# A change to a kernel

A Trainium2 kernel in Tile. Each change is traced through the code before it is run; then its result is given, and at the end why.

## The inputs

From the reference program:

~~~python
kernel_name = 'mk_decoder_preln_d1_seqx_r4_9d57a5'
~~~

The reference program's inputs, by name, type and shape:

~~~text
x: float32 [8, 256, 1024]
ctx_4096: float32 [8, 256, 1024]
L0_attn_Win: float32 [128, 1024]
L0_attn_bin: float32 [128]
L0_attn_ln1_w: float32 [4, 128]
L0_attn_ln1_b: float32 [4, 128]
L0_attn_phz_re: float32 [4, 128]
L0_attn_phz_im: float32 [4, 128]
L0_attn_lc_re: float32 [4, 128]
L0_attn_lc_im: float32 [4, 128]
L0_attn_sc_lin: float32 [4, 128]
L0_attn_ln2_w: float32 [4, 128]
L0_attn_ln2_b: float32 [4, 128]
L0_attn_W1: float32 [4, 512, 128]
L0_attn_b1: float32 [4, 512]
L0_attn_W2: float32 [4, 128, 512]
L0_attn_b2: float32 [4, 128]
L0_attn_lnl_w: float32 [128]
L0_attn_lnl_b: float32 [128]
L0_attn_Wout: float32 [1024, 128]
L0_attn_bout: float32 [1024]
L0_xattn_conv_w: float32 [1, 2, 7]
L0_xattn_bn_gamma: float32 [1]
L0_xattn_bn_beta: float32 [1]
L0_ffn_gate_w: float32 [1024, 8]
L0_ffn_expert_w: float32 [8, 1024, 1024]
~~~

## The kernel

This version passes the check below.

~~~python
from contextlib import ExitStack
import concourse.bass as bass
import concourse.tile as tile
from concourse import mybir
from concourse.masks import make_identity
from concourse._compat import with_exitstack
F32 = mybir.dt.float32
U8 = mybir.dt.uint8
I32 = mybir.dt.int32
AF = mybir.ActivationFunctionType
ALU = mybir.AluOpType
AX = mybir.AxisListType
P = 128
B, S, D = 8, 256, 1024
NT = B * S // P
DEPTH, DIM, DFF = 4, 128, 512
NK = D // P
NCH = 4
CT = 512
E = 8
EPS = 1e-5
TOPC = 154
DROP = S - TOPC
TILES = 5
CAP = TILES * P
META = 4
W = META + D
FAR = 1 << 20
SENT = -3.4028234663852886e38
TINY = 1e-30
TAPS = 7
PARTS = 4
GH = B * NK // PARTS
TRIALS = 5
SHARE = -0.2563
REACH = 0.6
SLOPE = 84.0
_COLS = {}
_at = 0
for _name, _n in (
    ("bin", 1), ("ln1_w", DEPTH), ("ln1_b", DEPTH), ("phz_re", DEPTH), ("phz_im", DEPTH),
    ("lc_re", DEPTH), ("lc_im", DEPTH), ("sc_lin", DEPTH), ("ln2_w", DEPTH), ("ln2_b", DEPTH),
    ("b1", DEPTH * 4), ("b2", DEPTH), ("lnl_w", 1), ("lnl_b", 1),
    ("conv_w", 2 * TAPS), ("bn_gamma", 1), ("bn_beta", 1),
):
    _COLS[_name] = (_at, _n)
    _at += _n
NVEC = _at
@with_exitstack
def decoder_kernel(ctx: ExitStack, tc: tile.TileContext, x, x_t, ctx_t, vecs, win_t, w1_t, w2_t, wout_t,
                   bout, gate_w, expert_w, out):
    nc = tc.nc
    const = ctx.enter_context(tc.tile_pool(name="const", bufs=1))
    until_routed = ctx.enter_context(ExitStack())
    xpool = until_routed.enter_context(tc.tile_pool(name="x", bufs=1, side="right"))
    maskp = ctx.enter_context(tc.tile_pool(name="mask", bufs=1))
    psum = ctx.enter_context(tc.tile_pool(name="psum", bufs=2, space=bass.MemoryType.PSUM))
    def ps_tp():
        return psum.tile([P, CT], F32, tag="tp", name="ps_tp", bufs=2)
    def ps_mm():
        return psum.tile([P, CT], F32, tag="mm", name="ps_mm", bufs=4)
    def ps_st():
        return psum.tile([P, CT], F32, tag="st", name="ps_st", bufs=2)
    ident = const.tile([P, P], F32, name="ident")
    make_identity(nc, ident)
    ones = const.tile([P, P], F32, name="ones")
    nc.gpsimd.memset(ones, 1.0)
    mean_w = const.tile([P, 1], F32, name="mean_w")
    nc.gpsimd.memset(mean_w, 1.0 / DIM)
    root = const.tile([P, NT // NCH], F32, name="minus_half")
    nc.gpsimd.memset(root, -0.5)
    center = const.tile([P, P], F32, name="center")
    nc.vector.tensor_scalar(center, ident, 1.0 / DIM, None, ALU.subtract)
    eps_t = const.tile([P, 1], F32, name="eps_t")
    nc.gpsimd.memset(eps_t, EPS)
    upper = const.tile([P, P], F32, name="upper")
    nc.gpsimd.memset(upper, 1.0)
    nc.gpsimd.affine_select(out=upper, in_=upper, pattern=[[1, P]], compare_op=ALU.is_gt, fill=0.0,
                            base=0, channel_multiplier=-1)
    def numbered(name, pattern, n, base=0, step=1):
        i = const.tile([P, n], I32, name=f"{name}_i")
        nc.gpsimd.iota(i, pattern=pattern, base=base, channel_multiplier=step)
        f = const.tile([P, n], F32, name=name)
        nc.gpsimd.tensor_copy(f, i)
        return f
    token = numbered("token", [[P, NT]], NT)
    myslot = numbered("myslot", [[P, E * TILES]], E * TILES)
    ebase = numbered("ebase", [[CAP, E]], E, step=0)
    spare = numbered("spare", [[1, 1]], 1, base=B * S)
    dram = ctx.enter_context(tc.tile_pool(name="dram", bufs=1, space=bass.MemoryType.DRAM))
    slots = dram.tile([E * CAP, W], F32, name="slots")
    normed_rows = dram.tile([B * S, D], F32, name="normed_rows")
    vec = const.tile([P, NVEC], F32, name="vec")
    nc.scalar.dma_start(out=vec, in_=vecs)
    gw = const.tile([P, NK, E], F32, name="gw")
    nc.scalar.dma_start(out=gw, in_=gate_w)
    bo = const.tile([P, D], F32, name="bo")
    nc.vector.memset(bo, 0.0)
    nc.scalar.dma_start(out=bo[0:1, :], in_=bout)
    def col(name, i=0):
        at, n = _COLS[name]
        return vec[:, at + i : at + i + 1]
    def cols(name):
        at, n = _COLS[name]
        return vec[:, at : at + n]
    xt = [xpool.tile([P, D], F32, tag=f"x{i}", name=f"x{i}") for i in range(NT)]
    zero = const.tile([P, W // 4], F32, name="zero")
    nc.gpsimd.memset(zero, 0.0)
    fills = []
    def after(ins, others, reason):
        for o in others:
            tc.add_manual_dep(ins, o.name, mybir.DependencyInfo(
                mybir.DependencyClass.Sync, mybir.DependencyReason.DATA), reason=reason)
    mask = maskp.tile([P, B, NK, S], U8, name="mask")
    def token_stats(pool, tiles):
        n = len(tiles)
        mv = pool.tile([P, n, 2], F32, tag="ts_mv", name="ts_mv", bufs=2)
        for q, t in enumerate(tiles):
            st = pool.tile([P, 2, 6], F32, tag="ts_st", name="ts_st", bufs=4)
            for g in range(2):
                nc.vector.bn_stats(st[:, g, :], t[:, g * CT : (g + 1) * CT])
            nc.vector.bn_aggr(mv[:, q, :], st)
        sd = pool.tile([P, n], F32, tag="ts_sd", name="ts_sd", bufs=2)
        nc.scalar.activation(sd, mv[:, :, 1], AF.Sqrt, bias=eps_t)
        rs = pool.tile([P, n], F32, tag="ts_rs", name="ts_rs", bufs=2)
        nc.vector.reciprocal(rs, sd)
        nm = pool.tile([P, n], F32, tag="ts_nm", name="ts_nm", bufs=2)
        nc.vector.scalar_tensor_tensor(nm, mv[:, :, 0], -1.0, rs, ALU.mult, ALU.mult)
        return rs, nm
    with ExitStack() as early:
        tkp = early.enter_context(tc.tile_pool(name="topk", bufs=1))
        with ExitStack() as dec:
            wp = dec.enter_context(tc.tile_pool(name="wdec", bufs=1))
            w1 = wp.tile([P, DEPTH, DFF], F32, name="w1")
            w2 = wp.tile([P, DEPTH, DFF // P, DIM], F32, name="w2")
            wo = wp.tile([P, D], F32, name="wo")
            b1 = wp.tile([P, DEPTH * 4], F32, name="b1f")
            shift = wp.tile([P, DEPTH + 1], F32, name="shift")
            def over_features(rb, rs):
                for q in range(4):
                    nc.tensor.transpose(rb[:, q * P : (q + 1) * P],
                                        rs[:, q : q + 1].to_broadcast([P, P]), ident)
            tabp = dec.enter_context(tc.tile_pool(name="tab", bufs=1))
            turn = tabp.tile([P, DEPTH, 2, S], F32, name="turn")
            turn_s = tabp.tile([P, DEPTH, 2, S], F32, name="turn_s")
            cosT, sinT = turn[:, :, 0, :], turn[:, :, 1, :]
            decay = tabp.tile([P, DEPTH], F32, name="decay")
            init_a = tabp.tile([P, DEPTH], F32, name="init_a")
            init_b = tabp.tile([P, DEPTH], F32, name="init_b")
            front = dec.enter_context(ExitStack())
            fp = front.enter_context(tc.tile_pool(name="front", bufs=2))
            win = fp.tile([P, NK, DIM], F32, name="win", bufs=1)
            nc.sync.dma_start(out=win, in_=win_t)
            xts = []
            for c in range(NCH):
                ts = []
                for g in range(2):
                    t = fp.tile([P, 4, CT], F32, tag="xT", name="xT", bufs=3)
                    nc.sync.dma_start(out=t, in_=x_t[c, :, 4 * g : 4 * g + 4, :])
                    ts.append(t)
                for i in range(4 * c, 4 * c + 4):
                    nc.scalar.dma_start(out=xt[i], in_=x[i * P : (i + 1) * P, :])
                xts.append(ts)
            nc.sync.dma_start(out=w1, in_=w1_t)
            nc.sync.dma_start(out=w2, in_=w2_t)
            nc.sync.dma_start(out=wo, in_=wout_t)
            with tc.tile_pool(name="tabtmp", bufs=1) as tt:
                def small(name):
                    return tt.tile([P, DEPTH], F32, tag=name, name=name)
                v = nc.vector
                pr, pi = cols("phz_re"), cols("phz_im")
                m0, m1, mg = small("m0"), small("m1"), small("mg")
                v.scalar_tensor_tensor(m0, pr, -1.0, pr, ALU.mult, ALU.max)
                v.scalar_tensor_tensor(m1, pi, -1.0, pi, ALU.mult, ALU.max)
                v.tensor_tensor(mg, m0, m1, ALU.max)
                some, none = small("some"), small("none")
                v.tensor_scalar(some, mg, TINY, None, ALU.is_ge)
                v.tensor_scalar(none, mg, TINY, None, ALU.is_lt)
                ms, inv = small("ms"), small("inv")
                v.tensor_scalar(ms, mg, TINY, None, ALU.max)
                v.reciprocal(inv, ms)
                v.tensor_tensor(inv, inv, some, ALU.mult)
                a, b = small("a"), small("b")
                v.tensor_tensor(a, pr, inv, ALU.mult)
                v.tensor_tensor(a, a, none, ALU.add)
                v.tensor_tensor(b, pi, inv, ALU.mult)
                n2, bb = small("n2"), small("bb")
                v.tensor_tensor(n2, a, a, ALU.mult)
                v.tensor_tensor(bb, b, b, ALU.mult)
                v.tensor_tensor(n2, n2, bb, ALU.add)
                n1, r0, r1 = small("n1"), small("r0"), small("r1")
                nc.scalar.activation(n1, n2, AF.Sqrt)
                v.reciprocal(r0, n1)
                v.tensor_tensor(r1, r0, r0, ALU.mult)
                v.tensor_tensor(r1, r1, n2, ALU.mult)
                v.tensor_scalar(r1, r1, -0.5, 1.5, ALU.mult, ALU.add)
                v.tensor_tensor(r1, r1, r0, ALU.mult)
                ur, ui = small("ur"), small("ui")
                v.tensor_tensor(ur, a, r1, ALU.mult)
                v.tensor_tensor(ui, b, r1, ALU.mult)
                mod = small("mod")
                v.tensor_tensor(mod, n2, r1, ALU.mult)
                v.tensor_tensor(mod, mod, mg, ALU.mult)
                nc.scalar.activation(decay, mod, AF.Tanh)
                lr, li, scl = cols("lc_re"), cols("lc_im"), cols("sc_lin")
                t0, t1 = small("t0"), small("t1")
                v.tensor_tensor(t0, lr, ur, ALU.mult)
                v.tensor_tensor(t1, li, ui, ALU.mult)
                v.tensor_tensor(t0, t0, t1, ALU.subtract)
                v.tensor_tensor(init_a, t0, scl, ALU.mult)
                t2, t3 = small("t2"), small("t3")
                v.tensor_tensor(t2, lr, ui, ALU.mult)
                v.tensor_tensor(t3, li, ur, ALU.mult)
                v.tensor_tensor(t2, t2, t3, ALU.add)
                v.scalar_tensor_tensor(init_b, t2, -1.0, scl, ALU.mult, ALU.mult)
                g = nc.gpsimd
                g.memset(cosT[:, :, 0:1], 1.0)
                g.memset(sinT[:, :, 0:1], 0.0)
                pc, ps = ur, ui
                n = 1
                while n < S:
                    lo, hi = slice(0, n), slice(n, 2 * n)
                    cb = pc.unsqueeze(2).to_broadcast([P, DEPTH, n])
                    sb = ps.unsqueeze(2).to_broadcast([P, DEPTH, n])
                    ta = tt.tile([P, DEPTH, S // 2], F32, tag="ta", name="ta", bufs=1)
                    tb = tt.tile([P, DEPTH, S // 2], F32, tag="tb", name="tb", bufs=1)
                    g.tensor_tensor(cosT[:, :, hi], cosT[:, :, lo], cb, ALU.mult)
                    g.tensor_tensor(ta[:, :, lo], sinT[:, :, lo], sb, ALU.mult)
                    g.tensor_tensor(cosT[:, :, hi], cosT[:, :, hi], ta[:, :, lo], ALU.subtract)
                    g.tensor_tensor(sinT[:, :, hi], sinT[:, :, lo], cb, ALU.mult)
                    g.tensor_tensor(tb[:, :, lo], cosT[:, :, lo], sb, ALU.mult)
                    g.tensor_tensor(sinT[:, :, hi], sinT[:, :, hi], tb[:, :, lo], ALU.add)
                    n *= 2
                    if n < S:
                        nc_, ns_ = small(f"pc{n}"), small(f"ps{n}")
                        q0 = small(f"pq{n}")
                        g.tensor_tensor(nc_, pc, pc, ALU.mult)
                        g.tensor_tensor(q0, ps, ps, ALU.mult)
                        g.tensor_tensor(nc_, nc_, q0, ALU.subtract)
                        g.tensor_tensor(ns_, pc, ps, ALU.mult)
                        g.tensor_tensor(ns_, ns_, ns_, ALU.add)
                        pc, ps = nc_, ns_
                for l in range(DEPTH):
                    g.tensor_scalar(turn_s[:, l], turn[:, l], col("sc_lin", l), None, ALU.mult)
            v = nc.vector
            off = fp.tile([P, NK], F32, name="off", bufs=1)
            v.tensor_reduce(off, win, AX.X, ALU.add)
            v.tensor_scalar(off, off, 1.0 / DIM, None, ALU.mult)
            v.tensor_tensor(win, win, off.unsqueeze(2).to_broadcast([P, NK, DIM]), ALU.subtract)
            om = ps_st()
            for k in range(NK):
                nc.tensor.matmul(out=om[:, 0:DIM], lhsT=ones, rhs=win[:, k, :], start=(k == 0),
                                 stop=(k == NK - 1))
            omm = fp.tile([P, DIM], F32, name="omm", bufs=1)
            v.tensor_scalar(omm, om[:, 0:DIM], 1.0 / D, None, ALU.mult)
            v.tensor_tensor(win, win, omm.unsqueeze(1).to_broadcast([P, NK, DIM]), ALU.subtract)
            bp = ps_st()
            nc.tensor.matmul(out=bp[:, 0:1], lhsT=center, rhs=col("bin"), start=True, stop=True)
            v.tensor_copy(shift[:, 0:1], bp[:, 0:1])
            h = []
            for c in range(NCH):
                mv = fp.tile([P, 4, 2], F32, tag="mv", name="mv")
                for q in range(4):
                    st = fp.tile([P, 2, 6], F32, tag="st", name="st", bufs=4)
                    for g in range(2):
                        v.bn_stats(st[:, g, :], xt[4 * c + q][:, g * CT : (g + 1) * CT])
                    v.bn_aggr(mv[:, q, :], st)
                ve = fp.tile([P, 4], F32, tag="ve0", name="ve0")
                v.tensor_scalar(ve, mv[:, :, 1], EPS, None, ALU.add)
                rs = fp.tile([P, 4], F32, tag="rs0", name="rs0")
                nc.gpsimd.tensor_tensor(rs, ve, root, ALU.pow)
                rb = ps_st()
                over_features(rb, rs)
                rbs = fp.tile([P, CT], F32, tag="rbs", name="rbs", bufs=1)
                nc.scalar.copy(rbs, rb)
                hps = ps_tp()
                for k in range(NK):
                    nc.tensor.matmul(out=hps, lhsT=win[:, k, :], rhs=xts[c][k // 4][:, k % 4, :],
                                     start=(k == 0), stop=(k == NK - 1))
                h0 = fp.tile([P, CT], F32, tag="h0", name="h0")
                v.tensor_tensor(h0, hps, rbs, ALU.mult)
                h.append(ps_mm())
                nc.tensor.matmul(out=h[c], lhsT=ident, rhs=h0, start=True, stop=True)
            t16 = fp.tile([P, 16], F32, name="t16", bufs=1)
            v.tensor_reduce(t16, w2.rearrange("p l k d -> p (l k) d"), AX.X, ALU.add)
            v.tensor_scalar(t16, t16, 1.0 / DIM, None, ALU.mult)
            for l in range(DEPTH):
                v.tensor_tensor(w2[:, l], w2[:, l], t16[:, 4 * l : 4 * l + 4].unsqueeze(2)
                                .to_broadcast([P, 4, DIM]), ALU.subtract)
            bp = ps_st()
            nc.tensor.matmul(out=bp[:, 0:DEPTH], lhsT=center, rhs=cols("b2"), start=True, stop=True)
            for l in range(DEPTH):
                v.tensor_tensor(shift[:, l + 1 : l + 2], shift[:, l : l + 1], bp[:, l : l + 1], ALU.add)
            bp = ps_st()
            for l in range(DEPTH):
                for f in range(4):
                    j = 4 * l + f
                    nc.tensor.matmul(out=bp[:, j : j + 1], lhsT=w1[:, l, f * P : (f + 1) * P],
                                     rhs=col("ln2_b", l), start=True, stop=True)
            v.tensor_tensor(b1, bp[:, 0 : 4 * DEPTH], cols("b1"), ALU.add)
            for l in range(DEPTH):
                v.tensor_scalar(w1[:, l], w1[:, l], col("ln2_w", l), None, ALU.mult)
            for g in range(2):
                o = slice(g * CT, (g + 1) * CT)
                bp = ps_st()
                nc.tensor.matmul(out=bp[0:1, :], lhsT=col("lnl_b"), rhs=wo[:, o], start=True,
                                 stop=True)
                v.tensor_tensor(bo[0:1, o], bo[0:1, o], bp[0:1, :], ALU.add)
                v.tensor_scalar(wo[:, o], wo[:, o], col("lnl_w"), None, ALU.mult)
            front.close()
            lp = dec.enter_context(tc.tile_pool(name="lay", bufs=2))
            def normed(c, l, tag):
                off = shift[:, l : l + 1]
                sq = lp.tile([P, CT], F32, tag="sq", name="sq")
                nc.scalar.activation(sq, h[c], AF.Square, bias=off)
                st = ps_st()
                for q in range(4):
                    nc.tensor.matmul(out=st[:, q : q + 1], lhsT=sq[:, q * P : (q + 1) * P], rhs=mean_w,
                                     start=True, stop=True)
                ve = lp.tile([P, 4], F32, tag="ve", name="ve", bufs=4)
                nc.vector.tensor_scalar(ve, st[:, 0:4], EPS, None, ALU.add)
                rs = lp.tile([P, 4], F32, tag="rs", name="rs", bufs=4)
                nc.gpsimd.tensor_tensor(rs, ve, root, ALU.pow)
                over_features(st, rs)
                rb = lp.tile([P, CT], F32, tag="rb", name="rb")
                nc.scalar.copy(rb, st)
                y = lp.tile([P, CT], F32, tag=tag, name=tag)
                nc.vector.scalar_tensor_tensor(y, h[c], off, rb, ALU.add, ALU.mult)
                return y
            def both(v, dims):
                return v.unsqueeze(dims).to_broadcast([P, 2, 2, S])
            for l in range(DEPTH):
                for c in range(NCH):
                    y = normed(c, l, "y")
                    s = lp.tile([P, 2, S], F32, tag="s", name="s")
                    nc.scalar.activation(s.rearrange("p a t -> p (a t)"), y, AF.Silu,
                                         bias=col("ln1_b", l), scale=col("ln1_w", l))
                    mi = lp.tile([P, 2, 2, S], F32, tag="mi", name="mi", bufs=2)
                    nc.vector.tensor_tensor(mi, both(s, 1), both(turn_s[:, l], 2), ALU.mult)
                    for a, ini in enumerate((init_a, init_b)):
                        for q in range(2):
                            nc.vector.tensor_tensor_scan(
                                mi[:, a, q, :], decay[:, l : l + 1].to_broadcast([P, S]),
                                mi[:, a, q, :], ini[:, l : l + 1], ALU.mult, ALU.add)
                    nc.vector.tensor_tensor(mi, mi, both(turn[:, l], 2), ALU.mult)
                    for a in range(2):
                        nc.tensor.matmul(out=h[c], lhsT=center,
                                         rhs=mi[:, a].rearrange("p q t -> p (q t)"),
                                         start=False, stop=(a == 1), skip_group_check=True)
                for c in range(NCH):
                    z = normed(c, l, "z")
                    fs = []
                    for f in range(DFF // P):
                        fps = ps_tp()
                        nc.tensor.matmul(out=fps, lhsT=w1[:, l, f * P : (f + 1) * P], rhs=z,
                                         start=True, stop=True)
                        ft = lp.tile([P, CT], F32, tag="f", name="f", bufs=5)
                        nc.scalar.activation(ft, fps, AF.Silu, bias=b1[:, 4 * l + f : 4 * l + f + 1])
                        fs.append(ft)
                    for f, ft in enumerate(fs):
                        nc.tensor.matmul(out=h[c], lhsT=w2[:, l, f, :], rhs=ft, start=False,
                                         stop=(f == DFF // P - 1), skip_group_check=True)
            for c in range(NCH):
                z = normed(c, DEPTH, "z")
                for q in range(4):
                    t = xt[4 * c + q]
                    for g in range(2):
                        o = slice(g * CT, (g + 1) * CT)
                        op = ps_tp()
                        nc.tensor.matmul(out=op, lhsT=z[:, q * P : (q + 1) * P], rhs=wo[:, o],
                                         start=True, stop=False)
                        nc.tensor.matmul(out=op, lhsT=ones, rhs=bo[:, o],
                                         start=False, stop=True)
                        nc.vector.tensor_tensor(t[:, o], t[:, o], op, ALU.add)
        v = nc.vector
        fails = tkp.tile([P, PARTS], F32, name="fails", bufs=1)
        place = tkp.tile([P, 8], F32, name="place", bufs=1)
        for r in range(8):
            nc.gpsimd.memset(place[:, r : r + 1], float(r + 1))
        power = tkp.tile([P, GH], F32, name="power", bufs=1)
        nc.gpsimd.memset(power, 0.5)
        def signs(n):
            return float(S - 2 * n)
        for hb in range(PARTS):
            ctx_h = tkp.tile([P, GH, S], F32, tag="ctx", name="ctx", bufs=2)
            for q in range(GH // 4):
                b, g = divmod(hb * (GH // 4) + q, 2)
                nc.sync.dma_start(out=ctx_h[:, 4 * q : 4 * q + 4, :].rearrange("p j c -> p (j c)"),
                                  in_=ctx_t[b, g])
            def small(name, n=1, dt=F32):
                shape = [P, GH] if n == 1 else [P, GH, n]
                return tkp.tile(shape, dt, tag=f"tk_{name}", name=f"tk_{name}", bufs=2)
            def pair(name, dt=F32):
                return tkp.tile([P, 2, GH], dt, tag=f"tk_{name}", name=f"tk_{name}", bufs=2)
            st = small("st", 6)
            for i in range(GH):
                v.bn_stats(st[:, i, :], ctx_h[:, i, :])
            sd = small("sd")
            v.tensor_scalar(sd, st[:, :, 2], 2.0 / S, TINY, ALU.mult, ALU.add)
            nc.gpsimd.tensor_tensor(sd, sd, power, ALU.pow)
            trial = pair("trial")
            ends = tkp.tile([P, 2, 2, GH], F32, tag="tk_ends", name="tk_ends", bufs=2)
            v.scalar_tensor_tensor(trial[:, 0], sd, -SHARE, st[:, :, 1], ALU.mult, ALU.subtract)
            v.scalar_tensor_tensor(ends[:, 0, 0], sd, REACH, trial[:, 0], ALU.mult, ALU.add)
            v.scalar_tensor_tensor(ends[:, 0, 1], sd, -REACH, trial[:, 0], ALU.mult, ALU.add)
            nc.gpsimd.memset(ends[:, 1, 0], signs(DROP - REACH * SLOPE))
            nc.gpsimd.memset(ends[:, 1, 1], signs(DROP + REACH * SLOPE))
            for n in range(TRIALS - 1):
                for i in range(GH):
                    junk = tkp.tile([P, S], F32, tag="tkj", name="tkj")
                    nc.scalar.activation(junk, ctx_h[:, i, :], AF.Sign, bias=trial[:, 0, i : i + 1],
                                         accum_out=trial[:, 1, i : i + 1])
                is_low, is_high = small("is_low", dt=U8), small("is_high", dt=U8)
                v.tensor_scalar(is_low, trial[:, 1], signs(DROP), None, ALU.is_gt)
                v.tensor_scalar(is_high, trial[:, 1], signs(DROP), None, ALU.is_le)
                for side, which in enumerate((is_low, is_high)):
                    v.copy_predicated(ends[:, :, side], which.unsqueeze(1).to_broadcast([P, 2, GH]),
                                      trial)
                aim = DROP + (3.5 if n == TRIALS - 2 else 2.5)
                wide, r, w = pair("wide"), small("r"), small("w")
                v.tensor_tensor(wide, ends[:, :, 1], ends[:, :, 0], ALU.subtract)
                v.reciprocal(r, wide[:, 1])
                v.scalar_tensor_tensor(w, ends[:, 1, 0], signs(aim), r, ALU.subtract, ALU.mult)
                v.scalar_tensor_tensor(w, w, -1.0, wide[:, 0], ALU.max, ALU.mult)
                trial = pair("trial")
                v.tensor_tensor(trial[:, 0], ends[:, 0, 0], w, ALU.subtract)
            t, up, m8 = small("t"), small("up"), small("m8", 8)
            v.tensor_scalar(t, trial[:, 0], -1.0, None, ALU.mult)
            for i in range(GH):
                hid = tkp.tile([P, S], F32, tag="hid", name="hid")
                v.tensor_scalar(hid, ctx_h[:, i, :], t[:, i : i + 1], 0.0, ALU.is_ge, ALU.add,
                                accum_out=up[:, i : i + 1])
                v.scalar_tensor_tensor(hid, hid, SENT, ctx_h[:, i, :], ALU.mult, ALU.add)
                v.max(m8[:, i, :], hid)
            k, kept, after_, same = small("k"), small("kept"), small("after"), small("same")
            v.tensor_scalar(k, up, -1.0, float(TOPC), ALU.mult, ALU.add)
            oh, prod = small("oh", 8), small("prod", 8)
            v.tensor_tensor(oh, place.unsqueeze(1).to_broadcast([P, GH, 8]),
                            k.unsqueeze(2).to_broadcast([P, GH, 8]), ALU.is_equal)
            v.tensor_tensor(prod, oh, m8, ALU.mult)
            v.tensor_reduce(kept, prod, AX.X, ALU.add)
            next_ = small("next", 7)
            v.tensor_tensor(next_, oh[:, :, 0:7], m8[:, :, 1:8], ALU.mult)
            v.tensor_reduce(after_, next_, AX.X, ALU.add)
            v.tensor_tensor(same, after_, kept, ALU.is_equal)
            v.scalar_tensor_tensor(same, k, 0.5, same, ALU.is_gt, ALU.mult)
            v.scalar_tensor_tensor(t, k, 0.0, t, ALU.is_equal, ALU.mult)
            v.tensor_tensor(t, t, kept, ALU.add)
            v.scalar_tensor_tensor(same, k, 7.5, same, ALU.is_gt, ALU.max)
            v.scalar_tensor_tensor(same, k, -0.5, same, ALU.is_lt, ALU.max)
            v.tensor_reduce(fails[:, hb : hb + 1], same, AX.X, ALU.max)
            for i in range(GH):
                b, j = divmod(hb * GH + i, NK)
                v.tensor_scalar(mask[:, b, j, :], ctx_h[:, i, :], t[:, i : i + 1], None, ALU.is_ge)
        fills.extend(
            nc.sync.dma_start(out=slots[i * P : (i + 1) * P, :].rearrange("p (a w) -> p a w", a=4),
                              in_=zero.unsqueeze(1).to_broadcast([P, 4, W // 4])).ins
            for i in range(E * TILES))
        bad = tkp.tile([P, 1], F32, name="bad", bufs=1)
        v.tensor_reduce(bad, fails, AX.X, ALU.max)
        bp = ps_st()
        nc.tensor.matmul(out=bp[0:1, 0:1], lhsT=bad, rhs=ones[:, 0:1], start=True, stop=True)
        any_ = tkp.tile([1, 1], I32, name="any", bufs=1)
        v.tensor_copy(any_, bp[0:1, 0:1])
        wrong = nc.values_load(any_[0:1, 0:1], min_val=0, max_val=P)
    with tc.If(wrong != 0):
        with tc.tile_pool(name="slow", bufs=2) as tkp:
            for b in range(B):
                for g in range(2):
                    raw = tkp.tile([P, 4, S], F32, tag="raw", name="raw", bufs=1)
                    nc.sync.dma_start(out=raw.rearrange("p j c -> p (j c)"), in_=ctx_t[b, g])
                    t = tkp.tile([P, 4, S], F32, tag="tk", name="tk")
                    nc.scalar.mul(t, raw[:, :, ::-1], -1.0)
                    for j in range(4):
                        w = t[:, j, :]
                        left = DROP
                        while left > 0:
                            m8 = tkp.tile([P, 8], F32, tag="m8", name="m8", bufs=4)
                            nc.vector.max(m8, w)
                            if left < 8:
                                nc.vector.memset(m8[:, left:8], SENT)
                            nc.vector.match_replace(w, m8, w, SENT)
                            left -= 8
                    nc.vector.tensor_scalar(mask[:, b, 4 * g : 4 * g + 4, :], t[:, :, ::-1], SENT,
                                            None, ALU.is_gt)
    rows = until_routed.enter_context(tc.tile_pool(name="rows", bufs=1, side="right"))
    pay = rows.tile([P, NT, W], F32, name="pay")
    ep = ctx.enter_context(tc.tile_pool(name="route", bufs=2))
    with tc.tile_pool(name="xattn", bufs=2) as cp:
        NC = B * NK
        smax = cp.tile([P, 2, B, NK], F32, name="smax", bufs=1)
        ssum = cp.tile([P, 2, B, NK], F32, name="ssum", bufs=1)
        xns = []
        for c in range(NCH):
            tiles = xt[4 * c : 4 * c + 4]
            rs, nm = token_stats(cp, tiles)
            for q, t in enumerate(tiles):
                xn = pay[:, 4 * c + q, META:W]
                nc.scalar.activation(xn, t, AF.Identity, bias=nm[:, q : q + 1],
                                     scale=rs[:, q : q + 1])
                xns.append(xn)
            for b in (2 * c, 2 * c + 1):
                for j in range(0, NK, 2):
                    tp = ps_tp()
                    for jj in range(2):
                        for u in range(2):
                            nc.tensor.transpose(
                                tp[:, jj * S + u * P : jj * S + (u + 1) * P],
                                xns[2 * b + u][:, (j + jj) * P : (j + jj + 1) * P], ident)
                    comb = cp.tile([P, 2, 2, S], F32, tag="comb", name="comb")
                    tv = tp.rearrange("p (j c) -> p j c", j=2)
                    nc.vector.tensor_tensor(comb[:, 0], tv, mask[:, b, j : j + 2, :], ALU.mult)
                    nc.vector.tensor_tensor(comb[:, 1], tv, comb[:, 0], ALU.subtract)
                    nc.vector.tensor_reduce(smax[:, :, b, j : j + 2], comb, AX.X, ALU.max)
                    for st in range(2):
                        for jj in range(2):
                            junk = cp.tile([P, S], F32, tag="junk", name="junk")
                            nc.scalar.activation(
                                junk, comb[:, st, jj, :], AF.Copy,
                                accum_out=ssum[:, st, b, j + jj : j + jj + 1])
        for st, n in ((0, TOPC), (1, DROP)):
            nc.vector.tensor_scalar(ssum[:, st], ssum[:, st], 1.0 / S, S / n, ALU.mult, ALU.mult)
        sh = []
        for base, edge in ((1, 0), (-1, 7)):
            m = cp.tile([P, P], F32, tag=f"sh{edge}", name=f"sh{edge}", bufs=1)
            nc.gpsimd.memset(m, 0.0)
            if base == 1:
                nc.gpsimd.tensor_copy(m[:, 1:P], ident[:, 0 : P - 1])
            else:
                nc.gpsimd.tensor_copy(m[:, 0 : P - 1], ident[:, 1:P])
            nc.gpsimd.memset(m.rearrange("p (g e) -> p g e", e=NK)[:, :, edge : edge + 1], 0.0)
            sh.append(m)
        HALO = TAPS // 2
        rows = []
        for src in (smax, ssum):
            tp = ps_tp()
            nc.tensor.transpose(tp[:, 0:P], src.rearrange("p s b j -> p (s b j)"), ident)
            r = cp.tile([P, P + 2 * HALO], F32, tag="row", name="row")
            nc.vector.tensor_copy(r[:, HALO : HALO + P], tp[:, 0:P])
            hl = ps_st()
            nc.tensor.matmul(out=hl[:, 0:HALO], lhsT=sh[0], rhs=r[:, P : P + HALO],
                             start=True, stop=True)
            nc.vector.tensor_copy(r[:, 0:HALO], hl[:, 0:HALO])
            hr = ps_st()
            nc.tensor.matmul(out=hr[:, 0:HALO], lhsT=sh[1], rhs=r[:, HALO : 2 * HALO],
                             start=True, stop=True)
            nc.vector.tensor_copy(r[:, HALO + P :], hr[:, 0:HALO])
            rows.append(r)
        z = cp.tile([P, P], F32, name="zc", bufs=1)
        for ch in range(2):
            for k in range(TAPS):
                w = col("conv_w", ch * TAPS + k)
                if ch == 0 and k == 0:
                    nc.vector.tensor_scalar(z, rows[0][:, 0:P], w, None, ALU.mult)
                else:
                    nc.vector.scalar_tensor_tensor(z, rows[ch][:, k : k + P], w, z, ALU.mult, ALU.add)
        half = cp.tile([P, P], F32, name="half", bufs=1)
        nc.gpsimd.memset(half, 0.0)
        for st in range(2):
            r = slice(st * NC, (st + 1) * NC)
            nc.gpsimd.memset(half[r, r], 1.0 / (B * D))
        def stream_mean(src):
            one = cp.tile([P, 1], F32, tag="one", name="one")
            nc.vector.tensor_reduce(one, src, AX.X, ALU.add)
            mp = ps_st()
            nc.tensor.matmul(out=mp[:, 0:1], lhsT=half, rhs=one, start=True, stop=True)
            got = cp.tile([P, 1], F32, tag="got", name="got")
            nc.vector.tensor_copy(got, mp[:, 0:1])
            return got
        nc.vector.tensor_scalar(z, z, stream_mean(z), None, ALU.subtract)
        zq = cp.tile([P, P], F32, name="zq", bufs=1)
        nc.vector.tensor_tensor(zq, z, z, ALU.mult)
        sd = cp.tile([P, 1], F32, name="bn_sd", bufs=1)
        nc.scalar.activation(sd, stream_mean(zq), AF.Sqrt, bias=eps_t)
        rsd = cp.tile([P, 1], F32, name="bn_rs", bufs=1)
        nc.vector.reciprocal(rsd, sd)
        nc.vector.tensor_scalar(z, z, rsd, col("bn_gamma"), ALU.mult, ALU.mult)
        nc.vector.tensor_scalar(z, z, col("bn_beta"), 0.0, ALU.add, ALU.max)
        ga = cp.tile([P, P], F32, name="ga", bufs=1)
        nc.scalar.activation(ga, z, AF.Sigmoid)
        tp = ps_tp()
        nc.tensor.transpose(tp[:, 0:P], ga, ident)
        gT = cp.tile([P, 2, B, NK], F32, name="gT", bufs=1)
        nc.vector.tensor_copy(gT.rearrange("p s b j -> p (s b j)"), tp[:, 0:P])
        gd = cp.tile([P, B, NK], F32, name="gd", bufs=1)
        nc.vector.tensor_tensor(gd, gT[:, 0], gT[:, 1], ALU.subtract)
        lg = ep.tile([P, NT, 2 * E], F32, name="lg", bufs=1)
        nc.gpsimd.memset(lg, SENT)
        nc.vector.tensor_copy(pay[:, :, 3], token)
        wover = ep.tile([P, NT, E], F32, name="wover", bufs=1)
        count = ep.tile([P, E], F32, name="count", bufs=1)
        TC = NT // NCH
        def grid(name, bufs=2):
            return ep.tile([P, TC, E], F32, tag=name, name=name, bufs=bufs)
        def over_experts(v):
            return v.unsqueeze(2).to_broadcast([P, TC, E])
        scatters = []
        def route(c, before):
            tiles = xt[TC * c : TC * c + TC]
            rs, nm = token_stats(ep, tiles)
            for q, t in enumerate(tiles):
                i = TC * c + q
                nc.scalar.dma_start(out=out[i * P : (i + 1) * P, :], in_=t)
                xn = pay[:, i, META:W]
                nc.scalar.activation(xn, t, AF.Identity, bias=nm[:, q : q + 1], scale=rs[:, q : q + 1])
                nc.sync.dma_start(out=normed_rows[i * P : (i + 1) * P, :], in_=xn)
                xT = ep.tile([P, D], F32, tag="xTr", name="xTr")
                for g in range(2):
                    tp = ps_mm()
                    for k in range(4):
                        kk = 4 * g + k
                        nc.tensor.transpose(tp[:, k * P : (k + 1) * P],
                                            xn[:, kk * P : (kk + 1) * P], ident)
                    if g == 0:
                        nc.scalar.copy(xT[:, 0:CT], tp)
                    else:
                        nc.vector.tensor_copy(xT[:, CT:D], tp)
                lp_ = ps_st()
                for k in range(NK):
                    nc.tensor.matmul(out=lp_[:, 0:E], lhsT=xT[:, k * P : (k + 1) * P],
                                     rhs=gw[:, k, :], start=(k == 0), stop=(k == NK - 1))
                nc.vector.tensor_copy(lg[:, i, 0:E], lp_[:, 0:E])
            at_c = slice(TC * c, TC * c + TC)
            m8 = ep.tile([P, TC, 8], F32, tag="top8", name="top8")
            left = ep.tile([P, TC, 2 * E], F32, tag="leftover", name="leftover")
            df, wt, sel = grid("df"), grid("wt"), grid("sel")
            for q in range(TC):
                nc.vector.max(m8[:, q, :], lg[:, TC * c + q, 0:E])
            nc.vector.tensor_tensor(df, lg[:, at_c, 0:E], m8[:, :, 0:1].to_broadcast([P, TC, E]),
                                    ALU.subtract)
            nc.scalar.activation(df, df, AF.Exp)
            nc.vector.memset(m8[:, :, 2:8], SENT)
            for q in range(TC):
                nc.vector.match_replace(left[:, q, :], m8[:, q, :], lg[:, TC * c + q, :], SENT)
            nc.vector.tensor_scalar(sel, left[:, :, 0:E], SENT, None, ALU.is_le)
            nc.vector.tensor_tensor(wt, sel, df, ALU.mult)
            tot = ep.tile([P, TC], F32, tag="tot", name="tot")
            nc.vector.tensor_reduce(tot, wt, AX.X, ALU.add)
            nc.vector.reciprocal(tot, tot)
            nc.vector.tensor_tensor(wt, wt, over_experts(tot), ALU.mult)
            rank = ps_st()
            for q in range(TC):
                o = slice(q * E, (q + 1) * E)
                first = before is None
                nc.tensor.matmul(out=rank[:, o], lhsT=upper, rhs=sel[:, q, :], start=True, stop=first)
                if not first:
                    nc.tensor.matmul(out=rank[:, o], lhsT=ones, rhs=before, start=False, stop=True)
                upto = ep.tile([P, E], F32, tag="upto", name="upto", bufs=6)
                if first:
                    nc.vector.tensor_copy(upto, sel[:, q, :])
                else:
                    nc.vector.tensor_tensor(upto, before, sel[:, q, :], ALU.add)
                before = upto
            rank = rank[:, 0 : TC * E].rearrange("p (q e) -> p q e", q=TC)
            over, slot, key = grid("over"), grid("slot"), grid("key")
            nc.vector.tensor_scalar(over, rank, float(CAP), None, ALU.is_ge)
            nc.vector.tensor_tensor(wover[:, at_c, :], wt, over, ALU.mult)
            by_e = ebase.unsqueeze(1).to_broadcast([P, TC, E])
            nc.vector.tensor_tensor(slot, rank, by_e, ALU.add)
            nc.vector.scalar_tensor_tensor(slot, over, float(FAR), slot, ALU.mult, ALU.add)
            nc.vector.tensor_scalar(key, sel, -float(FAR), float(FAR), ALU.mult, ALU.add)
            nc.vector.tensor_tensor(key, key, by_e, ALU.add)
            low = ep.tile([P, TC], F32, tag="low", name="low")
            nc.vector.tensor_reduce(low, key, AX.X, ALU.min)
            isa, isb = grid("isa"), grid("isb")
            nc.vector.tensor_tensor(isa, key, over_experts(low), ALU.is_equal)
            nc.vector.tensor_tensor(isb, sel, isa, ALU.subtract)
            places = []
            for m, (which, what) in enumerate(((isa, slot), (isb, slot), (isa, wt), (isb, wt))):
                prod = grid("prod")
                nc.vector.tensor_tensor(prod, which, what, ALU.mult)
                got = ep.tile([P, TC], F32, tag=f"got{m}", name=f"got{m}")
                nc.vector.tensor_reduce(got, prod, AX.X, ALU.add)
                nc.vector.tensor_copy(pay[:, at_c, (2, None, 0, 1)[m]], got) if m != 1 else None
                if m < 2:
                    at = ep.tile([P, TC], I32, tag=f"at{m}", name=f"at{m}", bufs=NCH)
                    nc.vector.tensor_copy(at, got)
                    places.append(at)
            for q in range(TC):
                for at in places:
                    move = nc.gpsimd.indirect_dma_start(
                        out=slots, out_offset=bass.IndirectOffsetOnAxis(ap=at[:, q : q + 1], axis=0),
                        in_=pay[:, TC * c + q, :], in_offset=None, bounds_check=E * CAP - 1,
                        oob_is_err=False).ins
                    for other in scatters:
                        tc.declare_no_dep(move, other, reason="distinct rows")
                    after(move, fills, "zeroes first")
                    scatters.append(move)
            return before
        before = None
        for b in range(B):
            for g in range(2):
                gate = cp.tile([P, 4, S], F32, tag="gate", name="gate")
                for j in range(4):
                    jj = 4 * g + j
                    nc.vector.tensor_scalar(gate[:, j, :], mask[:, b, jj, :], gd[:, b, jj : jj + 1],
                                            gT[:, 1, b, jj : jj + 1], ALU.mult, ALU.add)
                for u in range(2):
                    i = 2 * b + u
                    o = slice(g * CT, (g + 1) * CT)
                    tp = ps_tp()
                    for j in range(4):
                        nc.tensor.transpose(tp[:, j * P : (j + 1) * P],
                                            gate[:, j, u * P : (u + 1) * P], ident)
                    gx = cp.tile([P, CT], F32, tag="gx", name="gx")
                    nc.vector.tensor_tensor(gx, xns[i][:, o], tp, ALU.mult)
                    nc.gpsimd.tensor_tensor(xt[i][:, o], xt[i][:, o], gx, ALU.add)
            if b % 2:
                before = route(b // 2, before)
        total = ps_st()
        nc.tensor.matmul(out=total[:, 0:E], lhsT=ones, rhs=before, start=True, stop=True)
        nc.vector.tensor_copy(count, total[:, 0:E])
    until_routed.close()
    wpool = ctx.enter_context(tc.tile_pool(name="wexp", bufs=5))
    KH = NK // 2
    sp_ = ctx.enter_context(tc.tile_pool(name="slots", bufs=2))
    def load_weights(e):
        ws = []
        for g in range(2):
            for kh in range(2):
                w = wpool.tile([P, KH, CT], F32, tag="w", name="w")
                nc.sync.dma_start(
                    out=w,
                    in_=expert_w[e, kh * KH * P : (kh + 1) * KH * P, g * CT : (g + 1) * CT].rearrange(
                        "(k p) o -> p k o", p=P))
                ws.append(w)
        return ws
    def transposed(src):
        xT = sp_.tile([P, D], F32, tag="xT", name="xT", bufs=3)
        for g in range(2):
            tp = ps_tp()
            for k in range(4):
                kk = 4 * g + k
                nc.tensor.transpose(tp[:, k * P : (k + 1) * P], src[:, kk * P : (kk + 1) * P], ident)
            if g == 0:
                nc.scalar.copy(xT[:, 0:CT], tp)
            else:
                nc.vector.tensor_copy(xT[:, CT:D], tp)
        return xT
    def through(ws, xT, g):
        op = ps_mm()
        for k in range(NK):
            nc.tensor.matmul(out=op, lhsT=xT[:, k * P : (k + 1) * P],
                             rhs=ws[2 * g + k // KH][:, k % KH, :], start=(k == 0),
                             stop=(k == NK - 1))
        return op
    for e in range(E):
        ws = load_weights(e)
        sl = sp_.tile([P, TILES, W], F32, tag="sl", name="sl")
        fetch = nc.sync.dma_start(out=sl, in_=slots[e * CAP : (e + 1) * CAP, :].rearrange(
            "(t p) w -> p t w", p=P)).ins
        after(fetch, scatters, "rows in slots")
        def small(name, dt=F32):
            return sp_.tile([P, TILES], dt, tag=name, name=name)
        here = myslot[:, e * TILES : (e + 1) * TILES]
        first, wgt, used, to = small("first"), small("wgt"), small("used"), small("to", I32)
        nc.vector.tensor_tensor(first, sl[:, :, 2], here, ALU.is_equal)
        nc.vector.tensor_tensor(wgt, sl[:, :, 0], sl[:, :, 1], ALU.subtract)
        nc.vector.tensor_tensor(wgt, wgt, first, ALU.mult)
        nc.vector.tensor_tensor(wgt, wgt, sl[:, :, 1], ALU.add)
        nc.vector.tensor_scalar(used, myslot[:, 0:TILES], count[:, e : e + 1], None, ALU.is_lt)
        nc.vector.tensor_scalar(first, sl[:, :, 3], spare, None, ALU.subtract)
        nc.vector.tensor_tensor(first, first, used, ALU.mult)
        nc.vector.tensor_scalar(to, first, spare, None, ALU.add)
        for t in range(TILES):
            xT = transposed(sl[:, t, META:W])
            y = sp_.tile([P, D], F32, tag="y", name="y", bufs=3)
            for g in range(2):
                op = through(ws, xT, g)
                o = slice(g * CT, (g + 1) * CT)
                if g == 0:
                    nc.scalar.mul(y[:, o], op, wgt[:, t : t + 1])
                else:
                    nc.vector.tensor_scalar(y[:, o], op, wgt[:, t : t + 1], None, ALU.mult)
            nc.gpsimd.indirect_dma_start(
                out=out, out_offset=bass.IndirectOffsetOnAxis(ap=to[:, t : t + 1], axis=0),
                in_=y, in_offset=None, bounds_check=B * S + P - 1, compute_op=ALU.add)
    most = ep.tile([P, 1], F32, name="most", bufs=1)
    nc.vector.tensor_reduce(most, count, AX.X, ALU.max)
    nc.vector.tensor_scalar(most, most, float(CAP), None, ALU.is_gt)
    some = ep.tile([P, 1], I32, name="some_over", bufs=1)
    nc.vector.tensor_copy(some, most)
    full = nc.values_load(some[0:1, 0:1], min_val=0, max_val=1)
    with tc.If(full != 0):
        with tc.For_i(0, E) as e:
            ws = []
            for g in range(2):
                for kh in range(2):
                    w = wpool.tile([P, KH, CT], F32, tag="w", name="w")
                    nc.sync.dma_start(
                        out=w,
                        in_=expert_w[bass.ds(e, 1), kh * KH * P : (kh + 1) * KH * P,
                                     g * CT : (g + 1) * CT].rearrange("a (k p) o -> p (a k) o", p=P))
                    ws.append(w)
            we = sp_.tile([P, NT], F32, tag="we", name="we")
            nc.vector.tensor_copy(we, wover[:, :, bass.ds(e, 1)].rearrange("p i a -> p (i a)"))
            for i in range(NT):
                xn = sp_.tile([P, D], F32, tag="xn", name="xn")
                nc.sync.dma_start(out=xn, in_=normed_rows[i * P : (i + 1) * P, :])
                xT = transposed(xn)
                y = sp_.tile([P, D], F32, tag="y", name="y", bufs=3)
                nc.scalar.dma_start(out=y, in_=out[i * P : (i + 1) * P, :])
                for g in range(2):
                    op = through(ws, xT, g)
                    o = slice(g * CT, (g + 1) * CT)
                    nc.vector.scalar_tensor_tensor(y[:, o], op, we[:, i : i + 1], y[:, o],
                                                   ALU.mult, ALU.add)
                nc.scalar.dma_start(out=out[i * P : (i + 1) * P, :], in_=y)
def _laid_out(i):
    import numpy as np
    i = {k: np.asarray(v) for k, v in i.items()}
    a = {k[len("L0_attn_"):]: v for k, v in i.items() if k.startswith("L0_attn_")}
    vec = np.empty((P, NVEC), np.float32)
    def put(name, value):
        at, n = _COLS[name]
        vec[:, at : at + n] = value
    for name in ("ln1_w", "ln1_b", "phz_re", "phz_im", "lc_re", "lc_im", "sc_lin", "ln2_w", "ln2_b",
                 "b2"):
        put(name, a[name].T)
    for name in ("bin", "lnl_w", "lnl_b"):
        put(name, a[name][:, None])
    put("b1", a["b1"].reshape(DEPTH * 4, P).T)
    put("conv_w", i["L0_xattn_conv_w"].reshape(1, -1))
    put("bn_gamma", i["L0_xattn_bn_gamma"].reshape(1, 1))
    put("bn_beta", i["L0_xattn_bn_beta"].reshape(1, 1))
    ctx_t = i["ctx_4096"].reshape(B, S, 2, 4, P).transpose(0, 2, 4, 3, 1)
    return {
        "x": i["x"].reshape(B * S, D),
        "x_t": i["x"].reshape(NCH, CT, NK, P).transpose(0, 3, 2, 1),
        "ctx_t": ctx_t.reshape(B, 2, P, 4 * S),
        "vecs": vec,
        "win_t": a["Win"].T.reshape(NK, P, DIM).transpose(1, 0, 2),
        "w1_t": a["W1"].transpose(2, 0, 1),
        "w2_t": a["W2"].reshape(DEPTH, DIM, DFF // P, P).transpose(3, 0, 2, 1),
        "wout_t": a["Wout"].T,
        "bout": a["bout"].reshape(1, D),
        "gate_w": i["L0_ffn_gate_w"].reshape(NK, P, E).transpose(1, 0, 2),
        "expert_w": i["L0_ffn_expert_w"],
    }
def kernel(**inputs):
    import numpy as _np
    import concourse.bacc as _bacc
    import concourse.tile as _tile
    from concourse import mybir as _mybir
    from concourse.bass_utils import run_bass_kernel_spmd as _run
    nc = _bacc.Bacc("TRN2", target_bir_lowering=False, num_devices=1)
    arrays, args = {}, []
    for name, a in _laid_out(inputs).items():
        a = _np.ascontiguousarray(a)
        arrays[f"in_{name}_dram"] = a
        args.append(nc.dram_tensor(f"in_{name}_dram", a.shape, _mybir.dt.from_np(a.dtype), kind="ExternalInput").ap())
    args.append(nc.dram_tensor("out_0_dram", (B * S + P, D), F32, kind="ExternalOutput").ap())
    with _tile.TileContext(nc) as tc:
        decoder_kernel(tc, *args)
    r = _run(nc, [arrays], core_ids=[0])
    return r.results[0]["out_0_dram"][: B * S].reshape(B, S, D)
~~~

## The check

Each version is built for the chip and then run in the instruction-level simulator with its race detector on. The run must end, and the outputs must be finite and agree with the reference within bounds. A version can fail by a data race, a semaphore race, a deadlock, NaN or inf, wrong values, a read of memory that it has not written, or a refusal by the build. The simulator fills memory that was never written with NaN and refuses most reads of bytes that still belong to an earlier tile. Tile gives a tile its slot at its first write; tiles of one tag take their slots in the order in which the code first writes them, while other ready work may be reordered; a deadlock over slots is found when the kernel is built.

## Change 1, to the kernel above

~~~diff
--- before.py
+++ after.py
@@ -104,8 +104,6 @@
         at, n = _COLS[name]
         return vec[:, at : at + n]
     xt = [xpool.tile([P, D], F32, tag=f"x{i}", name=f"x{i}") for i in range(NT)]
-    zero = const.tile([P, W // 4], F32, name="zero")
-    nc.gpsimd.memset(zero, 0.0)
     fills = []
     def after(ins, others, reason):
         for o in others:
@@ -164,7 +162,7 @@
             nc.sync.dma_start(out=w1, in_=w1_t)
             nc.sync.dma_start(out=w2, in_=w2_t)
             nc.sync.dma_start(out=wo, in_=wout_t)
-            with tc.tile_pool(name="tabtmp", bufs=1) as tt:
+            with tc.high_priority(), tc.tile_pool(name="tabtmp", bufs=1) as tt:
                 def small(name):
                     return tt.tile([P, DEPTH], F32, tag=name, name=name)
                 v = nc.vector
@@ -327,6 +325,8 @@
                 y = lp.tile([P, CT], F32, tag=tag, name=tag)
                 nc.vector.scalar_tensor_tensor(y, h[c], off, rb, ALU.add, ALU.mult)
                 return y
+            zero = lp.tile([P, W], F32, name="zero", bufs=1)
+            nc.gpsimd.memset(zero, 0.0)
             def both(v, dims):
                 return v.unsqueeze(dims).to_broadcast([P, 2, 2, S])
             for l in range(DEPTH):
@@ -344,9 +344,13 @@
                                 mi[:, a, q, :], ini[:, l : l + 1], ALU.mult, ALU.add)
                     nc.vector.tensor_tensor(mi, mi, both(turn[:, l], 2), ALU.mult)
                     for a in range(2):
-                        nc.tensor.matmul(out=h[c], lhsT=center,
-                                         rhs=mi[:, a].rearrange("p q t -> p (q t)"),
-                                         start=False, stop=(a == 1), skip_group_check=True)
+                        turned = nc.tensor.matmul(
+                            out=h[c], lhsT=center, rhs=mi[:, a].rearrange("p q t -> p (q t)"),
+                            start=False, stop=(a == 1), skip_group_check=True).ins
+                for i in range(l * E * TILES // DEPTH, (l + 1) * E * TILES // DEPTH):
+                    fill = nc.sync.dma_start(out=slots[i * P : (i + 1) * P, :], in_=zero).ins
+                    after(fill, [turned], "not at the start")
+                    fills.append(fill)
                 for c in range(NCH):
                     z = normed(c, l, "z")
                     fs = []
@@ -452,10 +456,6 @@
             for i in range(GH):
                 b, j = divmod(hb * GH + i, NK)
                 v.tensor_scalar(mask[:, b, j, :], ctx_h[:, i, :], t[:, i : i + 1], None, ALU.is_ge)
-        fills.extend(
-            nc.sync.dma_start(out=slots[i * P : (i + 1) * P, :].rearrange("p (a w) -> p a w", a=4),
-                              in_=zero.unsqueeze(1).to_broadcast([P, 4, W // 4])).ins
-            for i in range(E * TILES))
         bad = tkp.tile([P, 1], F32, name="bad", bufs=1)
         v.tensor_reduce(bad, fails, AX.X, ALU.max)
         bp = ps_st()
~~~

### Trace

1. Hunks in order.
 - Hunk 1 removes `zero` `[P, W // 4]` from `const`, along with its memset.
 - Hunk 2 wraps the `tabtmp` block in `tc.high_priority()`. It touches `turn`, `turn_s`, `decay`, `init_a`, `init_b` and the small tags.
 - Hunk 3 adds `zero` `[P, W]`, `bufs=1`, to pool `lay`, with a GpSimd memset.
 - Hunk 4 names the centre matmul `turned` and adds ten fills of `slots` per layer on SP. Each has a Sync edge to `turned`, and each is appended to `fills`.
 - Hunk 5 removes the 40 old fills after the top-k loop.

2. Space first, because `lay` is alive together with `const`, `x`, `mask`, `topk`, `wdec` and `tab`. Sizes are bytes per partition, padded to 32.
 - `const`: four `[P,P]` tiles 2048; `mean_w`, `root`, `eps_t` 96; `token` pair 128; `myslot` pair 320; `ebase` pair 64; `spare` pair 64. NVEC is 1+36+16+4+2+14+2 = 75, so `vec` is 320. `gw` 256, `bo` 4096. Sum 7392 (8448 before, with the old `zero` at 1056).
 - `x`: 16 * 4096 = 65536. `mask`: 8*8*256 = 16384. Running total 89312.
 - `topk`, with GH = 4*16/4 = 16: `fails`, `place`, `power` 128; `ctx` 2*16384 = 32768; `st` 768; `sd` 128; `trial` 256; `ends` 512; `tkj` 1024; two U8 tags 128; `wide` 256; `r`, `w`, `t`, `up` 512; `m8` 1024; `hid` 1024; `k`, `kept`, `after`, `same` 512; `oh` and `prod` 2048; `next` 896; `bad` and `any` 64. Sum 42048. Running total 131360.
 - `wdec`: 8192+8192+4096+64+32 = 20576. Running total 151936.
 - `tab`: 16384+96 = 16480. Running total 168416.
 - `lay`: `sq`, `rb`, `y`, `z`, `s` 5*4096 = 20480; `ve` and `rs` 256; `mi` 8192; `f` 5*2048 = 10240. Sum 39168. The new `zero` is 1028*4 = 4112, padded to 4128, giving 43296.
 - Total 211712.

3. The Trainium skill's SBUF page gives 224 KiB less 16 KiB of scratch on trn2, so 212992 bytes. The total leaves about 1,200 bytes. The page writes "≈208", so the margin is thin, but the sum is below it. The other peak in that region is `front` plus `tabtmp`. `front` is win 4096, xT 24576, h0 4096, rbs 2048, omm 512, and about 550 of small tiles. `tabtmp` is 4096 for `ta` and `tb` plus 42 smalls of 32, which is 5440. Together they are about 41.3 thousand, below `lay`'s 43296. The peak is therefore the one summed, and it fits.

4. Later pools (`rows`, `route`, `xattn`, `wexp`, `slots`) open after `early` has closed. They gain 1056 bytes from the smaller `const`, so no growth occurs there.

5. Who writes `zero` before it is read? `nc.gpsimd.memset(zero, 0.0)` covers all `[P, W]`, and the fills read it whole. GpSimd writing SBUF is legal. The slot lies in bytes that belonged to `front`. The tile takes the slot at this memset, and Tile orders the memset after the accessors of the released tiles. The fill is a DMA on SP reading a tracked tile, so it waits for the memset's semaphore.

6. Could the bytes of `zero` be reused while fills are in flight? Pool `lay` closes with `dec`, and `rows` tiles may land there. The release of `zero` depends on all its accessors, and the forty DMAs are accessors through `in_=zero`. A later tenant waits for their completion. This closes the suspicion of overwriting.

7. Fill coverage: `range(l * E * TILES // DEPTH, (l + 1) * E * TILES // DEPTH)` with E*TILES = 40 and DEPTH = 4. l=0 gives 0..9, l=1 gives 10..19, l=3 gives 30..39. Rows `i * P : (i + 1) * P` end at 40*128 = 5120 = E*CAP. Every row of `slots` is written once. Shapes are `[128, 1028]` on both sides, F32, so no cast is needed on the SP queue. The outer dimension is 128 and each row is one run of 4112 bytes. The descriptor count is tiny against 65,535.

8. What is `turned` when the fills are traced? The loops over `c` and `a` rebind it, and the last binding is c=3, a=1, the closing centre matmul of layer l. It is already traced, so the edge points backwards. `after(fill, [turned], ...)` uses `o.name` on the `.ins` of the matmul, the same kind of object that the DMA call yields. The edge goes from TensorE to SP with Sync class, and a semaphore on the matmul is an engine-attached update, which fires on completion.

9. Can SP now deadlock? In trace order SP holds `win`, the eight xT loads, `w1`, `w2`, `wo`, then fills 0..9, 10..19, 20..29, 30..39, then the ctx loads. Fills of layer 0 wait for layer 0's centre matmul, which needs `h`, `mi`, `turn` and `w2`-independent data. All of its SP inputs are earlier loads. Layer 1's matmul needs nothing from a fill. The ctx loads feed `mask` and top-k, which no decoder instruction consumes. If the scheduler moves ctx loads ahead of fills, the third `ctx_h` waits for top-k work on VectorE, ACT and GpSimd. That work does not read `slots` or `zero`. No cycle appears in either order.

10. GpSimd and the new memset: it waits for `front` readers, and those end with `t16` and `h0` work. The GpSimd `pow` calls in `front` were traced earlier. The `pow` calls in `normed` need VectorE's `ve`. Nothing upstream of `front` waits on something behind the memset.

11. Do the scatters still follow the zeroes? `after(move, fills, "zeroes first")` runs in `route`, when `fills` holds all forty entries. `fetch` follows `scatters`. A scatter landing before a fill would lose rows, and the Sync edges exclude this. Unused slots read as 0, as before. Removing the old block takes away no wait, because the list is the same list with the same length.

12. `tc.high_priority()` changes only the choice among ready work. Does that break a value? `n1` waits for `m*`, which wait for the `vec` DMA. `ta` and `tb` have one buffer and eight generations (n = 1..128), first written in code order, all on GpSimd. The cosine update reads the old `cosT[:, :, lo]`, and `hi` is disjoint from it. `tb` reads `cosT` in `lo`, also unchanged. Each read of the previous result is a tracked dependency, including between the Q7 cores. The slot requests in the block concern `tabtmp` only, whose tags come before nothing they depend on. The `xt` DMAs on ACT may be issued after `Sqrt` or `Tanh`, and those two wait only for VectorE work fed by `vec`, a DMA traced before `xt`. If that DMA were queued behind them, ACT would hang, but a scheduler that emits an instruction after its predecessors places `vec` first.

13. PSUM: the `mm` tag holds the four accumulators `h`. The matmul arguments are unchanged: `start=False`, `stop=(a == 1)`, the same `rhs`. The fills touch no bank. Numerics are unchanged.

14. Weighing: no access is left unordered and no byte is read unwritten. The riskiest new access is the forty reads of `zero` inside a pool that is released. It is closed by Tile's release on accessors, with `after(move, fills, ...)` covering the DRAM side. The remaining doubt is the margin of about 1,200 bytes in step 3 and the builder's handling of the priority context. The forecast is that the version passes.

Verdict before the run: it passes the check (chance of passing: 86 in 100).

### Result

The version passed the check. It also gave the right result on a Trainium2 chip.

## Why change 1 passed

A near version produced NaN or inf:

~~~text
NonfiniteError: slots_103 has 231300 nan elements, 35.15625%
~~~

From that version to this one (the hunks that bear on the fault; 2 others are left out):

~~~diff
--- before.py
+++ after.py
@@ -105,4 +105,5 @@
         return vec[:, at : at + n]
     xt = [xpool.tile([P, D], F32, tag=f"x{i}", name=f"x{i}") for i in range(NT)]
+    fills = []
     def after(ins, others, reason):
         for o in others:
@@ -325,4 +326,6 @@
                 nc.vector.scalar_tensor_tensor(y, h[c], off, rb, ALU.add, ALU.mult)
                 return y
+            zero = lp.tile([P, W], F32, name="zero", bufs=1)
+            nc.gpsimd.memset(zero, 0.0)
             def both(v, dims):
                 return v.unsqueeze(dims).to_broadcast([P, 2, 2, S])
@@ -342,7 +345,11 @@
                     nc.vector.tensor_tensor(mi, mi, both(turn[:, l], 2), ALU.mult)
                     for a in range(2):
-                        nc.tensor.matmul(out=h[c], lhsT=center,
-                                         rhs=mi[:, a].rearrange("p q t -> p (q t)"),
-                                         start=False, stop=(a == 1), skip_group_check=True)
+                        turned = nc.tensor.matmul(
+                            out=h[c], lhsT=center, rhs=mi[:, a].rearrange("p q t -> p (q t)"),
+                            start=False, stop=(a == 1), skip_group_check=True).ins
+                for i in range(l * E * TILES // DEPTH, (l + 1) * E * TILES // DEPTH):
+                    fill = nc.sync.dma_start(out=slots[i * P : (i + 1) * P, :], in_=zero).ins
+                    after(fill, [turned], "not at the start")
+                    fills.append(fill)
                 for c in range(NCH):
                     z = normed(c, l, "z")
@@ -678,4 +685,5 @@
                     for other in scatters:
                         tc.declare_no_dep(move, other, reason="distinct rows")
+                    after(move, fills, "zeroes first")
                     scatters.append(move)
             return before
~~~

The easiest break is in DRAM. An expert's `fetch` reads all 640 rows of its range, including rows that no token was scattered to. Three things must hold:
- The forty fills cover all 5120 rows, through `range(l * E * TILES // DEPTH, (l + 1) * E * TILES // DEPTH)`.
- Each scatter follows them, through `after(move, fills, "zeroes first")`.
- `fetch` follows the scatters, through `after(fetch, scatters, "rows in slots")`.

The near version has neither `zero` nor fills. Its message fits the gap. 231300 elements are 225 rows of 1028, and 35.15625% of 640 * 1028 = 657920 elements is the same 231300. That total is the size of one expert's `fetch`, so the read is such a fetch, with 225 of its 640 rows never written. The deciding rule is the stated check: memory never written holds NaN.

In SBUF, the new 4128-byte `zero` takes the peak to 211712 bytes, below the about 208 KiB left by 224 KiB less 16 KiB of scratch. The memset writes it whole before the fills read it, and Tile holds its release for those reads. The edge to `turned` points backwards, and nothing upstream of that matmul waits for a fill, so it closes no cycle.

The trace in hindsight. The forecast was right. Steps 7 and 11 decided it: full coverage of `slots`, and fills before scatters before `fetch`. The recount of steps 2, 3 and 4 gives the same sums, among them 7392, 42048, 39168, 211712 and the margin of about 1,200 bytes; the 42 small tags and eight generations also hold. Two details are false, and neither changes the forecast. Step 12 says that the slot requests in the priority block concern `tabtmp` only, but `turn`, `turn_s`, `decay`, `init_a` and `init_b` of pool `tab` also have their first writes there; each has one buffer and one generation, so none waits for an earlier tile of its tag. Step 2 writes GH as 4*16/4, while the code has `B * NK // PARTS`, which is 8*8/4; both give 16. Step 3's use of 212992 bytes as the limit and step 12's account of how the priority context orders work rested partly on the builder's unseen behaviour; the pass settles that this version builds and runs. Agreement on the chip is a separate result, printed as well. The trace named no second fault.

To carry over. When the zero fill of a DRAM scatter buffer is moved, check that the fills still cover every row that the later fetch reads and that both order edges, fill to scatter and scatter to fetch, remain. Add up the SBUF peak of the pools alive where the zero source now sits.
